# A change to a kernel

A Trainium2 kernel in raw Bass for eight cores. Each change is traced through the code before it is run; then its result is given, and at the end why.

## The inputs

From the reference program:

~~~python
kernel_name = 'mk_macaron_d1_jaxref_4096_cfb55e'
def setup_inputs(seed: int = 0):
    np.random.seed(seed)
    _w = jnp.asarray
    def _L0_attn_setup():
        import jax, jax.numpy as jnp
        import numpy as np
        BH = 32
        BW = 32
        key = jax.random.key(seed)
        k1, k2, k3, k4 = jax.random.split(key, 4)
        B, S, K, N = (2, 2048, 4096, 4096)
        data = jax.random.normal(k1, (B, S, K), dtype=jnp.float32)
        weight = jax.random.normal(k2, (N, K), dtype=jnp.float32) * 0.02
        bias = jax.random.normal(k3, (N,), dtype=jnp.float32) * 0.02
        Nb, Kb = (N // BH, K // BW)
        block_on = jax.random.uniform(k4, (Nb, Kb)) < 0.3
        mask = jnp.repeat(jnp.repeat(block_on, BH, axis=0), BW, axis=1).astype(jnp.int32)
        return {'data': data, 'mask': mask, 'weight': weight, 'bias': bias}
    _L0_attn_in = _L0_attn_setup()
    def _L0_ffn_setup():
        import jax, jax.numpy as jnp
        import numpy as np
        H = 4096
        I = 11008
        B, S = (4, 2048)
        def _dequant(wq, scale):
            return wq.astype(jnp.float32) * scale[:, None]
        key = jax.random.key(seed)
        ks = jax.random.split(key, 7)
        x = jax.random.normal(ks[0], (B, S, H), dtype=jnp.float32)
        gate_wq = jax.random.randint(ks[1], (I, H), -127, 128, dtype=jnp.int32)
        up_wq = jax.random.randint(ks[2], (I, H), -127, 128, dtype=jnp.int32)
        down_wq = jax.random.randint(ks[3], (H, I), -127, 128, dtype=jnp.int32)
        gate_scale = jax.random.uniform(ks[4], (I,), dtype=jnp.float32) * 0.01 + 0.0001
        up_scale = jax.random.uniform(ks[5], (I,), dtype=jnp.float32) * 0.01 + 0.0001
        down_scale = jax.random.uniform(ks[6], (H,), dtype=jnp.float32) * 0.01 + 0.0001
        return {'x': x, 'gate_wq': gate_wq, 'gate_scale': gate_scale, 'up_wq': up_wq, 'up_scale': up_scale, 'down_wq': down_wq, 'down_scale': down_scale}
    _L0_ffn_in = _L0_ffn_setup()
    _d = {
        "L0_attn_data": _L0_attn_in["data"],
        "L0_attn_mask": _L0_attn_in["mask"],
        "L0_attn_weight": _L0_attn_in["weight"],
        "L0_attn_bias": _L0_attn_in["bias"],
        "L0_ffn_gate_wq": _L0_ffn_in["gate_wq"],
        "L0_ffn_gate_scale": _L0_ffn_in["gate_scale"],
        "L0_ffn_up_wq": _L0_ffn_in["up_wq"],
        "L0_ffn_up_scale": _L0_ffn_in["up_scale"],
        "L0_ffn_down_wq": _L0_ffn_in["down_wq"],
        "L0_ffn_down_scale": _L0_ffn_in["down_scale"],
    }
    _x0 = _d["L0_attn_data"]
    _d["L0_attn_data"] = jax.random.normal(jax.random.fold_in(jax.random.key(seed), 1), (1, 8192, 4096), dtype=_x0.dtype)
    del _x0
    return _d
~~~

## The kernel

This version passes the check below. Parts that the changes do not touch are left out, as marked.

~~~python
import numpy as np
import concourse.bass as bass
import concourse.mybir as mybir
from contextlib import ExitStack
from concourse.bass_utils import run_bass_kernel_spmd
F32 = mybir.dt.float32
BF16 = mybir.dt.bfloat16
I8 = mybir.dt.int8
AF = mybir.ActivationFunctionType
ALU = mybir.AluOpType
NCORE = 8
S = 1024
NP = 43
NJ = 16
EPS = 1e-5
NU = 128
WSUM = ((0, 1, ALU.add), (2, 1, ALU.add), (0, 3, ALU.add), (2, 0, ALU.subtract), (3, 1, ALU.subtract))
BLOCKS = ((0, 0), (1, 1), (1, 0), (0, 1))
DPART = (((0, 8), (8, 7)), ((15, 6), (21, 8)), ((29, 8), (37, 6)))
DSLOT = (((0, 0), (0, 8)), ((1, 0), (0, 0)), ((0, 8), (0, 0)))
NEXT = 6
UG = 2 * NP
UD = 3 * NJ
U_D0 = UG
U_AT = UG + UD
U_G1 = U_AT + NJ
U_D1 = U_G1 + UG
U_GU = (0, U_G1)
U_D = (U_D0, U_D1)
NW = 2 * (UG + UD)
BATCH = ((0, 1), (1, 1), (2, 2), (4, 4), (8, 2), (10, 2), (12, 3), (15, 1))
BAT_MID = 5
LNB = 9 * len(BATCH)
UNITS_AT = {}
# ... lines 35 to 42 left out
def order(g, hp):
    return (1, 0) if (g == 1 and hp == NJ - 1) else (0, 1)
def prod(u, half, o):
    return 7 * (2 * u + half) + o + 1
def whalf(n):
    ps, r = divmod(n, NW)
    if r < 2 * UG:
        return ps, U_GU[ps] + r // 2, r % 2, 8
    v, h = divmod(r - 2 * UG, 2)
    g, hp = divmod(v, NJ)
    return ps, U_D[ps] + v, h, DPART[g][order(g, hp)[h]][1]
def build_nc():
    nc = bass.Bass("TRN2", target_bir_lowering=False)
    xin = nc.dram_tensor("xin", [2 * NJ, 128, S], F32, kind="ExternalInput").ap()
    guw = nc.dram_tensor("guw", [NP, 2, 2, 128, 4096], I8, kind="ExternalInput").ap()
    dw = nc.dram_tensor("dw", [NJ, 128, NP * 512], I8, kind="ExternalInput").ap()
    aw = nc.dram_tensor("aw", [NU, 128, 1024], F32, kind="ExternalInput").ap()
    mk = nc.dram_tensor("mk", [128, 128 * 1024], I8, kind="ExternalInput").ap()
    gs = nc.dram_tensor("gs", [128, 2 * NP], F32, kind="ExternalInput").ap()
    us = nc.dram_tensor("us", [128, 2 * NP], F32, kind="ExternalInput").ap()
    ds = nc.dram_tensor("ds", [128, 2 * NJ], F32, kind="ExternalInput").ap()
    bi = nc.dram_tensor("bi", [128, 2 * NJ], F32, kind="ExternalInput").ap()
    yt = nc.dram_tensor("yt", [2 * NJ, 128, S], F32, kind="ExternalOutput").ap()
    xscr = nc.dram_tensor("xscr", [2 * NJ, 128, S], F32, kind="Internal").ap()
    pscr = nc.dram_tensor("pscr", [7, 128, NP, 512], BF16, kind="Internal").ap()
    w7 = nc.dram_tensor("w7", [NJ, 7, 128, NJ, 128], BF16, kind="Internal").ap()
    bmd = nc.dram_tensor("bmd", [128, 128], BF16, kind="Internal").ap()
    with ExitStack() as ctx:
        E = ctx.enter_context
        opA = E(nc.sbuf_tensor("opA", [128, 7, NJ, 512], BF16))
        wreg = E(nc.sbuf_tensor("wreg", [128, 13312], BF16))
        R = E(nc.sbuf_tensor("R", [128, 32768], BF16))
        scmb = E(nc.sbuf_tensor("scmb", [128, 2 * NP], F32))
        hds = E(nc.sbuf_tensor("hds", [128, 2 * NJ], F32))
        nhds = E(nc.sbuf_tensor("nhds", [128, 2 * NJ], F32))
        bi_s = E(nc.sbuf_tensor("bi_s", [128, 2 * NJ], F32))
        ones = E(nc.sbuf_tensor("ones", [128, 32], BF16))
        onesf = E(nc.sbuf_tensor("onesf", [128, 128], F32))
        sqm = E(nc.sbuf_tensor("sqm", [128, S], BF16))
        stx = E(nc.sbuf_tensor("stx", [128, S], BF16))
        ps = E(nc.psum_tensor("ps", [128, 8, 512], F32))
        def sem(name):
            return E(nc.semaphore("s_" + name))
# ... lines 86 to 89 left out
        product = sem("product")
        bank = [sem(f"bank{o}") for o in range(7)]
        x_ld = [sem(f"x_ld{j}") for j in range(NJ)]
        sq_done = sem("sq_done")
        sq_used = sem("sq_used")
        st_done = sem("st_done")
        mean_mm = sem("mean_mm")
        e2_mm = sem("e2_mm")
        mean_ev = sem("mean_ev")
        e2_ev = sem("e2_ev")
        ln_b = sem("ln_b")
        r2_step = sem("r2_step")
        rs_done = sem("rs_done")
        p_mul = sem("p_mul")
        p_sc = sem("p_sc")
        p_cmb = sem("p_cmb")
        p_out = [sem("p_out0"), sem("p_out1")]
        p_in = [[sem(f"p_in{h}_{o}") for o in range(7)] for h in range(2)]
        x_in = [sem("x_in0"), sem("x_in1")]
        x_out = [sem("x_out0"), sem("x_out1")]
        y_out = [sem("y_out0"), sem("y_out1")]
        mk_in = [sem("mk_in0"), sem("mk_in1")]
        mk_sum = sem("mk_sum")
        bm_done = sem("bm_done")
        bm_out = sem("bm_out")
        bm_in = sem("bm_in")
        aw_in = [sem("aw_in0"), sem("aw_in1")]
        wm_done = sem("wm_done")
        wm_cmb = sem("wm_cmb")
        wm_out = [sem("wm_out0"), sem("wm_out1")]
        w7_in = [sem(f"w7_in{s}") for s in range(13)]
        c_mul = sem("c_mul")
        x_add = sem("x_add")
        block = E(nc.Block())
        r2 = R[:, 0:2048].bitcast(F32)
        xbf = R[:, 2048:32768].rearrange("p (s n) -> p s n", n=S)
        cg = R[:, 2048:6144].bitcast(F32).rearrange("p (c n) -> p c n", c=4)
        cu = R[:, 6144:10240].bitcast(F32).rearrange("p (c n) -> p c n", c=4)
        pst = R[:, 10240:17408].rearrange("p (b o n) -> p b o n", b=2, o=7)
        ptmp = R[:, 17408:18432].rearrange("p (c n) -> p c n", c=2)
        m2 = R[:, 10240:12288].bitcast(F32)
        awb = R[:, 18432:22528].bitcast(F32).rearrange("p (b n) -> p b n", b=2)
        mkb = R[:, 18432:22528].bitcast(I8).rearrange("p (b n) -> p b n", b=2)
# ... lines 133 to 138 left out
        ext = R[:, 2048:23552].rearrange("p (o s n) -> p o s n", o=7, s=NEXT)
        xst = R[:, 24576:32768].bitcast(F32).rearrange("p (b c n) -> p b c n", b=2, c=2)
        cat = R[:, 20480:24576].bitcast(F32).rearrange("p (c n) -> p c n", c=4)
        stf = stx[:, :].bitcast(F32)
# ... lines 143 to 148 left out
        NCONST = 16 * 4
        C11, C12, C21, C22 = 0, 1, 2, 3
        def opnd(g, part, o, k):
            where, s0 = DSLOT[g][part]
            return (ext if where else opA)[:, o, s0 + k, :]
        def seq(ps_, g, hp):
            return 64 * ps_ + 16 * g + hp
        def slots_kept(idx):
            return (0, 22, 18)[idx]
        @block.tensor
        def _(t):
            def mm8(bk, o, n, lhs, rhs, first, end, inc):
                for k in range(n):
                    m = t.matmul(ps[:, bk, :], lhs(k), rhs(k),
                                 start=(first and k == 0), stop=(end and k == n - 1))
                if inc:
                    m.then_inc(product, 1)
            def wtile(n, o, k, cnt):
                if o < 2:
                    return raw[n % 2][:, (o * cnt + k) * 128:(o * cnt + k + 1) * 128]
                return wsum[o - 2][:, k * 128:(k + 1) * 128]
            def wait_weights(n, o):
                if o == 0:
                    t.wait_ge(raw_in[n % 2], 16 * (n // 2 + 1))
                if o >= 2:
                    t.wait_ge(comb, 5 * n + o - 1)
            def stats(m, src):
                t.wait_ge(sq_done, m + 1)
                first, end = m % 32 == 0, m % 32 == 31
                for h in range(2):
                    t.matmul(ps[32 * h:32 * h + 32, 7, :], ones[:, :], src[:, 512 * h:512 * h + 512],
                             start=first, stop=end)
                for h in range(2):
                    mm = t.matmul(ps[64 + 32 * h:96 + 32 * h, 7, :], ones[:, :],
                                  sqm[:, 512 * h:512 * h + 512], start=first, stop=end)
                mm.then_inc(sq_used, 1)
            def stat_src(idx, c):
                return xbf[:, c, :] if c < slots_kept(idx) else stx[:, :]
            def ln_tail(idx, u):
                t.wait_ge(st_done, idx + 1)
                if u:
                    t.wait_ge(bank[5], u)
                    t.wait_ge(bank[6], u)
                for h in range(2):
                    t.matmul(ps[:, 5 + h, :], onesf[32 * h:32 * h + 32, :],
                             stf[32 * h:32 * h + 32, :], start=True, stop=True).then_inc(mean_mm, 1)
                if u:
                    t.wait_ge(bank[3], u)
                    t.wait_ge(bank[4], u)
                for h in range(2):
                    mm = t.matmul(ps[:, 3 + h, :], onesf[64 + 32 * h:96 + 32 * h, :],
                                  stf[64 + 32 * h:96 + 32 * h, :], start=True, stop=True)
                mm.then_inc(e2_mm, 1)
            def chase(idx, u, weight, ready):
                starts = {j: b for b, (j, _) in enumerate(BATCH)}
                for j in range(NJ):
                    if j in starts:
                        t.wait_ge(ln_b, LNB * idx + 9 * (starts[j] + 1))
                    for o in range(7):
                        if j == 0:
                            if u:
                                t.wait_ge(bank[o], u)
                            if o == 3:
                                t.wait_ge(e2_ev, idx + 1)
# ... lines 213 to 220 left out
            def gate_up(ps_):
                n0 = NW * ps_
                chase(2 * ps_, U_GU[ps_], lambda h, o, k: wtile(n0 + h, o, k, 8),
                      lambda h, o: wait_weights(n0 + h, o))
                for q in range(1, UG):
                    u = U_GU[ps_] + q
                    for half in range(2):
                        n = n0 + 2 * q + half
                        for o in range(7):
                            if half == 0:
                                t.wait_ge(bank[o], u)
                            wait_weights(n, o)
                            mm8(o, o, 8, lambda k: wtile(n, o, k, 8),
                                lambda k: opA[:, o, 8 * half + k, :], half == 0, half == 1, True)
            def down(ps_):
                for g in range(3):
                    for hp in range(NJ):
                        u = U_D[ps_] + NJ * g + hp
                        for h2, part in enumerate(order(g, hp)):
                            n = NW * ps_ + 2 * UG + 2 * (NJ * g + hp) + h2
                            cnt = DPART[g][part][1]
                            for o in range(7):
                                if h2 == 0:
                                    t.wait_ge(bank[o], u)
                                if hp == 0:
                                    t.wait_ge(p_in[part][o], 16 * (3 * ps_ + g + 1))
                                wait_weights(n, o)
                                mm8(o, o, cnt, lambda k: wtile(n, o, k, cnt),
                                    lambda k: opnd(g, part, o, k), h2 == 0, h2 == 1, True)
                                if ps_ == 0 and g == 2 and hp and h2 == 0:
                                    if o == 3:
                                        stats(32 + 2 * hp - 2, stat_src(1, 2 * hp - 1))
                                    if o == 5:
                                        stats(32 + 2 * hp - 1, stat_src(1, 2 * hp - 2))
            def attn():
                def ready(h, o):
                    i = 7 * h + o
                    t.wait_ge(w7_in[i % 13], 16 * (i // 13 + 1))
                chase(1, U_AT, lambda h, o, k: ring[(7 * h + o) % 13][:, k, :], ready)
                for a in range(1, NJ):
                    for half in range(2):
                        for o in range(7):
                            i = 14 * a + 7 * half + o
                            if half == 0:
                                t.wait_ge(bank[o], U_AT + a)
                            t.wait_ge(w7_in[i % 13], 16 * (i // 13 + 1))
                            mm8(o, o, 8, lambda k: ring[i % 13][:, k, :],
                                lambda k: opA[:, o, 8 * half + k, :], half == 0, half == 1, True)
                            if half == 0 and o == 6:
                                stats(64 + 2 * a - 2, stat_src(2, 2 * a - 1))
                            if half == 1 and o == 1:
                                stats(64 + 2 * a - 1, stat_src(2, 2 * a - 2))
# ... lines 273 to 288 left out
        def _(v):
            def wsums(n, i):
                cnt = whalf(n)[3]
                if i == 0:
                    v.wait_ge(raw_in[n % 2], 16 * (n // 2 + 1))
                a, b, op = WSUM[i]
                blk = raw[n % 2]
                w = cnt * 128
                v.tensor_tensor(wsum[i][:, 0:w], blk[:, a * w:(a + 1) * w], blk[:, b * w:(b + 1) * w],
                                op=op).then_inc(comb, 1)
            def next_sums(n, u, half, o):
                if o >= 2 and n + 1 < 2 * NW and n + 1 != NW:
                    v.wait_ge(product, prod(u, half, o))
                    wsums(n + 1, o - 2)
            def ln_means(idx):
                for h in range(2):
                    v.wait_ge(mean_mm, 2 * idx + h + 1)
                    if h == 0:
                        v.wait_ge(sq_used, 32 * (idx + 1))
                    v.tensor_copy(sqm[:, 512 * h:512 * h + 512], ps[:, 5 + h, :]).then_inc(mean_ev, 1)
            def one(out, a, b, op):
                return v.tensor_tensor(out, a, b, op=op).then_inc(ln_b, 1)
            def ops(j, cnt, pair, mean, base):
                js = slice(j, j + cnt)
# ... lines 313 to 318 left out
                one(x21, x21, mean[0], ALU.subtract)
                v.wait_ge(ln_b, base + 2)
                one(opA[:, 2, js, :], b2, b5, ALU.add)
                v.wait_ge(ln_b, base + 4)
                one(opA[:, 0, js, :], x12, b5, ALU.subtract)
                one(opA[:, 1, js, :], x21, b2, ALU.subtract)
# ... lines 325 to 345 left out
            def ld_need(idx, j):
                if j == 15:
                    return 32 + 16 * idx
                if idx == 0:
                    return 16
                if idx == 1:
                    return 32 if j >= 11 else 0
                return 48 if j >= 11 else 32 if j >= 9 else 0
            def layernorm_steps(idx):
                v.wait_ge(e2_ev, idx + 1)
                v.tensor_tensor(m2[:, :], sqm[:, :], sqm[:, :], op=ALU.mult).then_inc(r2_step, 1)
                v.wait_ge(r2_step, 3 * idx + 1)
                v.scalar_tensor_tensor(r2[:, :], r2[:, :], EPS, m2[:, :], op0=ALU.add,
                                       op1=ALU.subtract).then_inc(r2_step, 1)
                v.wait_ge(r2_step, 3 * idx + 2)
                v.reciprocal(r2[:, :], r2[:, :]).then_inc(r2_step, 1)
            def fold(u, o, c):
                pb = ps[:, o, :]
                if o == 2:
                    v.wait_ge(bank[0], u + 1)
                    v.wait_ge(bank[1], u + 1)
                    v.tensor_tensor(c[:, C11, :], pb, c[:, C21, :], op=ALU.add)
                    v.tensor_tensor(c[:, C22, :], pb, c[:, C12, :], op=ALU.add).then_inc(bank[2], 1)
                if o == 3:
                    v.wait_ge(bank[2], u + 1)
                    v.tensor_tensor(c[:, C21, :], pb, c[:, C21, :], op=ALU.add)
                    v.tensor_tensor(c[:, C22, :], c[:, C22, :], pb, op=ALU.subtract).then_inc(bank[3], 1)
                if o == 4:
                    v.tensor_tensor(c[:, C12, :], pb, c[:, C12, :], op=ALU.add)
                    v.tensor_tensor(c[:, C11, :], c[:, C11, :], pb, op=ALU.subtract).then_inc(bank[4], 1)
                if o == 5:
                    v.wait_ge(bank[3], u + 1)
                    v.tensor_tensor(c[:, C22, :], pb, c[:, C22, :], op=ALU.add).then_inc(bank[5], 1)
                if o == 6:
                    v.wait_ge(bank[4], u + 1)
                    v.tensor_tensor(c[:, C11, :], pb, c[:, C11, :], op=ALU.add).then_inc(bank[6], 1)
            def p_step(ps_, P, k):
                n = NP * ps_ + P
# ... lines 384 to 388 left out
                if k < 4:
                    if k == 0:
                        v.wait_ge(bank[5], U_GU[ps_] + 2 * P + 2)
                        v.wait_ge(bank[6], U_GU[ps_] + 2 * P + 2)
                    i = 2 * P + (1 if c in (C21, C22) else 0)
                    v.scalar_tensor_tensor(cu[:, c, :], cg[:, c, :], scmb[:, i:i + 1], cu[:, c, :],
                                           op0=ALU.mult, op1=ALU.mult).then_inc(p_mul, 1)
                elif k < 8:
# ... lines 397 to 402 left out
                    v.wait_ge(p_mul, 4 * n + k - 3)
                    v.tensor_tensor(dst[c], cu[:, c, :], r2[:, tok], op=ALU.mult).then_inc(p_sc, 1)
                else:
                    v.wait_ge(p_sc, 4 * n + 4)
                    o, x, y, op = ((0, C12, C22, ALU.subtract), (1, C21, C11, ALU.subtract),
                                   (2, C11, C22, ALU.add), (5, C11, C12, ALU.add),
                                   (6, C21, C22, ALU.add))[k - 8]
                    v.tensor_tensor(p[:, o, :], dst[x], dst[y], op=op).then_inc(p_cmb, 1)
            def mask_unit(m):
                a, jb = divmod(m, 8)
# ... lines 413 to 429 left out
            P_AT = ((0, 1, 2, 3), (), (4, 5), (6, 7), (8, 9), (10, 11), (12,))
            def gate_up(ps_):
                for q in range(UG):
                    u = U_GU[ps_] + q
                    P, up = divmod(q, 2)
                    c = cu if up else cg
                    for half in range(2):
                        n = NW * ps_ + 2 * q + half
                        for o in range(7):
                            if half == 1 and o >= 2:
                                v.wait_ge(product, prod(u, 1, o))
                                fold(u, o, c)
                            if not (q == 0 and half == 0):
                                next_sums(n, u, half, o)
                            if half == 0 and not up and P:
                                for k in P_AT[o]:
                                    p_step(ps_, P - 1, k)
                        if q == 0 and half == 1:
                            layernorm_steps(2 * ps_)
                        if ps_ == 0 and half != up:
                            for m in UNITS_AT.get((P, up), ()):
                                mask_unit(m)
                    if ps_ == 0 and q == RED_Q0 + NU // RED_PER:
                        v.wait_ge(mk_sum, NU)
                        v.tensor_scalar(m01s[:, :], bsum[:, :], 0.0, None, op0=ALU.is_gt).then_inc(bm_done, 1)
            def residual(u, o, b, hp):
                pb = ps[:, o, :]
                x = xst[:, b, :, :]
                tgt = {C11: x[:, 0, 0:512], C12: x[:, 0, 512:1024], C21: x[:, 1, 0:512], C22: x[:, 1, 512:1024]}
                todo = (((C12, 1), (C22, 1)), ((C11, 1), (C21, 1)), ((C11, 1), (C22, 1)), ((C21, 1), (C22, 0)),
                        ((C12, 1), (C11, 0)), ((C22, 1),), ((C11, 1),))[o]
                if o >= 2:
                    v.wait_ge(bank[o - 1], u + 1)
                for i, (c, plus) in enumerate(todo):
                    ch = 2 * hp + (1 if c in (C21, C22) else 0)
                    sc = (hds if plus else nhds)[:, ch:ch + 1]
                    r = v.scalar_tensor_tensor(tgt[c], pb, sc, tgt[c], op0=ALU.mult, op1=ALU.add)
                r.then_inc(bank[o], 1)
            def down(ps_):
                for g in range(3):
                    for hp in range(NJ):
                        u = U_D[ps_] + NJ * g + hp
                        s = seq(ps_, g, hp)
                        for h2 in range(2):
                            n = NW * ps_ + 2 * UG + 2 * (NJ * g + hp) + h2
                            for o in range(7):
                                if h2 == 1:
                                    v.wait_ge(product, prod(u, 1, o))
                                    if o == 0:
                                        v.wait_ge(x_in[s % 2], 16 * (s // 2 + 1))
                                    residual(u, o, s % 2, hp)
                                next_sums(n, u, h2, o)
                                if g == 0 and hp == 0 and h2 == 0:
                                    for k in P_AT[o]:
                                        p_step(ps_, NP - 1, k)
            def attn():
                for a in range(NJ):
                    u = U_AT + a
                    s = 48 + a
                    for o in range(2, 7):
                        v.wait_ge(product, prod(u, 1, o))
                        fold(u, o, cat)
                    if a == 0:
                        layernorm_steps(1)
                        v.wait_ge(rs_done, 1)
                    v.wait_ge(x_in[s % 2], 16 * (s // 2 + 1))
                    for i, c in enumerate((C12, C21, C22, C11)):
                        tok = slice(512, 1024) if c in (C12, C22) else slice(0, 512)
                        if i == 2:
                            v.wait_ge(bank[5], u + 1)
                            v.wait_ge(bank[6], u + 1)
                        v.tensor_tensor(cat[:, c, :], cat[:, c, :], r2[:, tok], op=ALU.mult).then_inc(c_mul, 1)
                    for i, c in enumerate((C12, C21, C22, C11)):
                        ch = 1 if c in (C21, C22) else 0
                        tok = slice(512, 1024) if c in (C12, C22) else slice(0, 512)
                        tgt = xst[:, s % 2, ch, tok]
                        v.wait_ge(c_mul, 4 * a + i + 1)
                        v.scalar_tensor_tensor(tgt, cat[:, c, :], bi_s[:, 2 * a + ch:2 * a + ch + 1], tgt,
                                               op0=ALU.add, op1=ALU.add).then_inc(x_add, 1)
            def first_sums(n):
                for i in range(5):
                    wsums(n, i)
            def consts():
                v.memset(ones[:, :], 1.0).then_inc(consts_ok, 1)
                v.memset(onesf[:, :], 1.0 / (32 * 4096)).then_inc(consts_ok, 1)
                v.wait_ge(consts_in, NCONST)
                v.tensor_tensor(scmb[:, :], gs_s, us_s, op=ALU.mult).then_inc(consts_ok, 1)
                v.tensor_scalar(hds[:, :], ds_s, 0.5, None, op0=ALU.mult).then_inc(consts_ok, 1)
                v.tensor_scalar(nhds[:, :], ds_s, -0.5, None, op0=ALU.mult).then_inc(consts_ok, 1)
                v.wait_ge(consts_ok, 5)
                first_sums(0)
            def after_attn():
                v.wait_ge(product, prod(U_G1 - 1, 1, 6))
                first_sums(NW)
            layernorm(0, 0, 0, consts)
            gate_up(0)
            down(0)
            layernorm(1, None, None, lambda: None)
            attn()
            layernorm(2, NW, U_G1, after_attn)
            gate_up(1)
            down(1)
        @block.scalar
        def _(s):
            def square(m, src):
                s.wait_ge(sq_used, m) if m else None
                s.activation(sqm[:, :], src, AF.Square).then_inc(sq_done, 1)
            def chunk(idx, m, c, src):
                if c >= slots_kept(idx):
                    s.wait_ge(sq_used, m)
                dst = xbf[:, c, :] if c < slots_kept(idx) else stx[:, :]
                s.activation(dst, src, AF.Copy)
                square(m, src)
            def ln_stats(idx):
                s.wait_ge(sq_used, 32 * (idx + 1))
                s.activation(stf[:, :], ps[:, 7, :], AF.Copy).then_inc(st_done, 1)
                s.wait_ge(e2_mm, idx + 1)
                s.activation(r2[:, :], ps[:, 3:5, :].rearrange("p b n -> p (b n)"), AF.Copy).then_inc(e2_ev, 1)
            def first_two(u, c):
                s.wait_ge(product, prod(u, 1, 0))
                s.activation(c[:, C12, :], ps[:, 0, :], AF.Copy).then_inc(bank[0], 1)
                s.wait_ge(product, prod(u, 1, 1))
                s.activation(c[:, C21, :], ps[:, 1, :], AF.Copy).then_inc(bank[1], 1)
            def gate_up(ps_):
                for q in range(UG):
                    P, up = divmod(q, 2)
                    n = NP * ps_ + P
                    if n:
                        s.wait_ge(p_sc if up else p_mul, 4 * n)
                    first_two(U_GU[ps_] + q, cu if up else cg)
                    if ps_ == 0 and q >= RED_Q0:
                        for r in range((q - RED_Q0) * RED_PER, min(NU, (q - RED_Q0 + 1) * RED_PER)):
                            ck = r // 4
                            if r % 4 == 0:
                                s.wait_ge(mk_in[ck % 2], 16 * (ck // 2 + 1))
                            if r:
                                s.wait_ge(mk_sum, r)
                            s.activation(junk[:, :], mkb[:, ck % 2, 1024 * (r % 4):1024 * (r % 4 + 1)],
                                         AF.Copy, accum_out=bsum[:, r:r + 1]).then_inc(mk_sum, 1)
            def two_chunks(idx, hp, u, sq_, done):
                x = xst[:, sq_ % 2, :, :]
                m = 32 * idx + 2 * hp
                done(u, 1)
                chunk(idx, m, 2 * hp + 1, x[:, 1, :])
                done(u, 0)
                chunk(idx, m + 1, 2 * hp, x[:, 0, :])
            def bank_done(u, ch):
                s.wait_ge(bank[6 - ch], u + 1)
            def add_done(u, ch):
                s.wait_ge(x_add, 4 * (u - U_AT) + (3 if ch else 4))
            for c in range(32):
                s.wait_ge(x_ld[c // 2], 16)
                square(c, xbf[:, c, :] if c < 30 else R[:, 1024 * (c - 30):1024 * (c - 29)])
            ln_stats(0)
            gate_up(0)
            for hp in range(NJ):
                two_chunks(1, hp, U_D[0] + 2 * NJ + hp, seq(0, 2, hp), bank_done)
            ln_stats(1)
            for a in range(NJ):
                if a:
                    s.wait_ge(x_add, 4 * a)
                first_two(U_AT + a, cat)
                if a == 0:
                    s.wait_ge(r2_step, 6)
                    s.activation(r2[:, :], r2[:, :], AF.Sqrt).then_inc(rs_done, 1)
                two_chunks(2, a, U_AT + a, 48 + a, add_done)
            ln_stats(2)
            gate_up(1)
        @block.gpsimd
        def _(q):
            def load_raw(n):
                ps_, u, half, cnt = whalf(n)
                if n >= 2:
                    _, u2, h2, _ = whalf(n - 2)
                    q.wait_ge(product, prod(u2, h2, 1))
                    q.wait_ge(comb, 5 * (n - 1))
                if NW <= n < NW + 2:
                    q.wait_ge(product, prod(U_G1 - 1, 1, 6))
                if u < U_D[ps_]:
                    P, up = divmod(u - U_GU[ps_], 2)
                    src = guw[P, up, half]
                else:
                    g, hp = divmod(u - U_D[ps_], NJ)
                    P0, _ = DPART[g][order(g, hp)[half]]
                    src = dw[hp, :, 512 * P0:512 * (P0 + cnt)]
                q.dma_start(out=raw[n % 2][:, 0:512 * cnt], in_=src).then_inc(raw_in[n % 2], 16)
            def load_x(j, src, slot):
                dst = xbf[:, slot:slot + 2, :] if slot is not None else R[:, 0:2048].rearrange("p (c n) -> p c n", c=2)
                q.dma_start(out=dst, in_=src[2 * j:2 * j + 2].rearrange("c p s -> p c s")).then_inc(x_ld[j], 16)
            def load_last(idx, src):
                q.wait_ge(ln_b, LNB * idx + 9)
                load_x(15, src, 0)
            def stored(n):
                for b in range(2):
                    q.wait_ge(x_out[b], 16 * (n // 2))
            for j in range(NJ):
                load_x(j, xin, 2 * j if j < 15 else None)
                if j == 7:
                    load_raw(0)
                    load_raw(1)
            load_last(0, xin)
            for n in range(2, NW):
                load_raw(n)
            q.wait_ge(sq_done, 64)
            stored(48)
            for j in range(11, 15):
                load_x(j, xscr, 2 * j)
            load_last(1, xscr)
            load_raw(NW)
            load_raw(NW + 1)
            q.wait_ge(sq_done, 96)
            stored(64)
            for j in range(9, 15):
                load_x(j, xscr, 2 * j)
            load_last(2, xscr)
            for n in range(NW + 2, 2 * NW):
                load_raw(n)
        @block.sync
        def _(y):
            def store_p(ps_, P):
                n = NP * ps_ + P
                y.wait_ge(p_cmb, 5 * (n + 1))
                y.dma_start(out=pscr[:, :, P, :].rearrange("o p n -> p o n"),
                            in_=pst[:, n % 2, :, :]).then_inc(p_out[n % 2], 16)
            def load_p(ps_, g, part, o):
                P0, cnt = DPART[g][part]
                where, s0 = DSLOT[g][part]
                y.dma_start(out=(ext if where else opA)[:, o, s0:s0 + cnt, :],
                            in_=pscr[o, :, P0:P0 + cnt, :]).then_inc(p_in[part][o], 16)
            def load_x(n, src, ch):
                if n >= 2:
                    y.wait_ge(x_out[n % 2], 16 * (n // 2))
                y.dma_start(out=xst[:, n % 2, :, :],
                            in_=src[2 * ch:2 * ch + 2].rearrange("c p s -> p c s")).then_inc(x_in[n % 2], 16)
            def store_x(n, dst, ch, done):
                y.dma_start(out=dst[2 * ch:2 * ch + 2].rearrange("c p s -> p c s"),
                            in_=xst[:, n % 2, :, :]).then_inc(done[n % 2], 16)
            def mk_load(ck):
                if ck >= 2:
                    y.wait_ge(mk_sum, 4 * (ck - 1))
                else:
                    y.wait_ge(ln_b, LNB)
                y.dma_start(out=mkb[:, ck % 2, :], in_=mk[:, 4096 * ck:4096 * (ck + 1)]).then_inc(mk_in[ck % 2], 16)
            def aw_load(m):
                if m >= 2:
                    y.wait_ge(wm_done, m - 1)
                else:
                    y.wait_ge(mk_sum, NU)
                y.dma_start(out=awb[:, m % 2, :], in_=aw[m]).then_inc(aw_in[m % 2], 16)
            def wm_store(m):
                a, jb = divmod(m, 8)
                b = m % 2
                js = slice(2 * jb, 2 * jb + 2)
                blk = wmb[:, b, :].rearrange("p (j k r n) -> p j k r n", j=2, k=2, r=2)
                y.wait_ge(wm_done, m + 1)
                y.dma_start(out=w7[a, 0, :, js, :], in_=blk[:, :, 0, 0, :]).then_inc(wm_out[b], 16)
                y.dma_start(out=w7[a, 1, :, js, :], in_=blk[:, :, 1, 1, :]).then_inc(wm_out[b], 16)
                y.wait_ge(wm_cmb, 5 * (m + 1))
                y.dma_start(out=w7[a, 2:7, :, js, :].rearrange("o p j n -> p o j n"),
                            in_=wm5[:, b, :, :, :]).then_inc(wm_out[b], 16)
            def gate_up(ps_):
                for P in range(NP):
                    if P:
                        store_p(ps_, P - 1)
                    if ps_ == 0:
                        for q in (2 * P, 2 * P + 1):
                            if q >= RED_Q0:
                                for r in range((q - RED_Q0) * RED_PER, min(NU, (q - RED_Q0 + 1) * RED_PER)):
                                    if r % 4 == 0:
                                        mk_load(r // 4)
                            if q == RED_Q0 + NU // RED_PER:
                                y.wait_ge(bm_done, 1)
                                y.dma_start(out=bmd[:, :], in_=m01s[:, :]).then_inc(bm_out, 16)
                                y.wait_ge(bm_out, 16)
                                rows = bmd.rearrange("(k b) n -> b k n", b=4)
                                for b in range(4):
                                    y.dma_start(out=m01[32 * b:32 * b + 32, :, :],
                                                in_=rows[b].unsqueeze(0).broadcast_to([32, 32, 128])
                                                ).then_inc(bm_in, 16)
                                aw_load(0)
                                aw_load(1)
                        for m in UNITS_AT.get((P, 0), []) + UNITS_AT.get((P, 1), []):
                            wm_store(m)
                            if m + 2 < NU:
                                aw_load(m + 2)
            def down(ps_):
                u_last = U_GU[ps_] + UG - 1
                n0 = 64 * ps_
                if ps_ == 0:
                    for b in range(2):
                        y.wait_ge(wm_out[b], 48 * (NU // 2))
                else:
                    y.wait_ge(ln_b, 3 * LNB)
                load_x(n0, xscr if ps_ else xin, 0)
                for part in range(2):
                    for o in range(7):
                        y.wait_ge(product, prod(u_last, part, o))
                        if part == 0 and o == 0:
                            for b in range(2):
                                y.wait_ge(p_out[b], 16 * ((NP * ps_ + NP - b) // 2))
                        load_p(ps_, 0, part, o)
                for g in range(3):
                    for hp in range(NJ):
                        u = U_D[ps_] + NJ * g + hp
                        n = seq(ps_, g, hp)
                        fin = ps_ == 1 and g == 2
                        if g < 2 or hp < NJ - 1:
                            nxt = n + 1
                            if ps_ == 0 and g == 2 and hp:
                                y.wait_ge(sq_done, 32 + 2 * hp)
                            if ps_ == 1 and g == 2 and hp >= 1:
                                y.wait_ge(y_out[nxt % 2], 16 * ((hp + 1) // 2))
                                y.dma_start(out=xst[:, nxt % 2, :, :],
                                            in_=xscr[2 * hp + 2:2 * hp + 4].rearrange("c p s -> p c s")
                                            ).then_inc(x_in[nxt % 2], 16)
                            else:
                                load_x(nxt, xin if (ps_ == 0 and g == 0 and hp < NJ - 1) else xscr, (hp + 1) % NJ)
                        if g == 0 and hp == 0:
                            store_p(ps_, NP - 1)
                        if g < 2 and hp == 1:
                            y.wait_ge(product, prod(u, 0, 6))
                            if g == 0:
                                for b in range(2):
                                    y.wait_ge(p_out[b], 16 * ((NP * ps_ + NP + 1 - b) // 2))
                            for o in range(7):
                                load_p(ps_, g + 1, 0, o)
                        if g < 2 and hp == NJ - 1:
                            for o in range(7):
                                y.wait_ge(product, prod(u, 0, o))
                                load_p(ps_, g + 1, 1, o)
                        y.wait_ge(bank[5], u + 1)
                        y.wait_ge(bank[6], u + 1)
                        store_x(n, yt if fin else xscr, hp, y_out if fin else x_out)
            def attn():
                def w7_load(i):
                    a, r = divmod(i, 14)
                    half, o = divmod(r, 7)
                    if i >= 13:
                        pa, pr = divmod(i - 13, 14)
                        y.wait_ge(product, prod(U_AT + pa, pr // 7, pr % 7))
                    y.dma_start(out=ring[i % 13], in_=w7[a, o, :, 8 * half:8 * half + 8, :]
                                ).then_inc(w7_in[i % 13], 16)
                def put(a):
                    y.wait_ge(x_add, 4 * (a + 1))
                    store_x(48 + a, xscr, a, x_out)
                y.wait_ge(product, prod(U_AT - 1, 1, 6))
                for i in range(14 * NJ):
                    w7_load(i)
                    a, r = divmod(i, 14)
                    if i == 20:
                        y.wait_ge(ln_b, 2 * LNB)
                        load_x(48, xscr, 0)
                        load_x(49, xscr, 1)
                    if r == 9 and a >= 2:
                        put(a - 2)
                        y.wait_ge(sq_done, 64 + 2 * (a - 1))
                        load_x(48 + a, xscr, a)
                for a in (NJ - 2, NJ - 1):
                    put(a)
            for dst, src in ((gs_s, gs), (us_s, us), (ds_s, ds), (bi_s[:, :], bi)):
                y.dma_start(out=dst, in_=src[:, :]).then_inc(consts_in, 16)
            gate_up(0)
            down(0)
            attn()
            gate_up(1)
            down(1)
            for b in range(2):
                y.wait_ge(y_out[b], 16 * (NJ // 2))
    return nc
_NC_CACHE = None
def _get_nc():
    global _NC_CACHE
    if _NC_CACHE is None:
        _NC_CACHE = build_nc()
    return _NC_CACHE
def kernel(L0_attn_data, L0_attn_mask, L0_attn_weight, L0_attn_bias,
           L0_ffn_gate_wq, L0_ffn_gate_scale, L0_ffn_up_wq, L0_ffn_up_scale,
           L0_ffn_down_wq, L0_ffn_down_scale):
    x = np.ascontiguousarray(np.asarray(L0_attn_data, dtype=np.float32)).reshape(8192, 4096)
    mask = np.asarray(L0_attn_mask, dtype=np.int32)
# ... lines 810 to 839 left out
    for c in range(NCORE):
        xs = np.ascontiguousarray(x[c * S:(c + 1) * S, :].T).reshape(2 * NJ, 128, S)
        in_maps.append({"xin": xs, "guw": guw, "dw": dwl, "aw": awl, "mk": mkl,
                        "gs": gs2, "us": us2, "ds": ds2, "bi": bi2})
    res = run_bass_kernel_spmd(nc, in_maps, core_ids=list(range(NCORE)))
    out = np.empty((8192, 4096), np.float32)
    for c in range(NCORE):
        ytc = np.asarray(res.results[c]["yt"])
        out[c * S:(c + 1) * S, :] = ytc.reshape(4096, S).T
    return out.reshape(1, 8192, 4096)
~~~

## The check

Each version is built for the chip and then run in the instruction-level simulator with its race detector on. The run must end, and the outputs must be finite and agree with the reference within bounds. A version can fail by a data race, a semaphore race, a deadlock, NaN or inf, wrong values, a read of memory that it has not written, or a refusal by the build. The simulator fills memory that was never written with NaN and refuses most reads of bytes that still belong to an earlier tile.

## Change 1, to the kernel above

~~~diff
--- before.py
+++ after.py
@@ -108,6 +108,7 @@
         x_in = [sem("x_in0"), sem("x_in1")]
         x_out = [sem("x_out0"), sem("x_out1")]
         y_out = [sem("y_out0"), sem("y_out1")]
+        wm_all = sem("wm_all")
         mk_in = [sem("mk_in0"), sem("mk_in1")]
         mk_sum = sem("mk_sum")
         bm_done = sem("bm_done")
@@ -566,6 +567,41 @@
                                 s.wait_ge(mk_sum, r)
                             s.activation(junk[:, :], mkb[:, ck % 2, 1024 * (r % 4):1024 * (r % 4 + 1)],
                                          AF.Copy, accum_out=bsum[:, r:r + 1]).then_inc(mk_sum, 1)
+            def load_x(n, src, ch):
+                if n >= 2:
+                    s.wait_ge(x_out[n % 2], 16 * (n // 2))
+                s.dma_start(out=xst[:, n % 2, :, :],
+                            in_=src[2 * ch:2 * ch + 2].rearrange("c p s -> p c s")).then_inc(x_in[n % 2], 16)
+            def store_x(n, dst, ch, done):
+                s.dma_start(out=dst[2 * ch:2 * ch + 2].rearrange("c p s -> p c s"),
+                            in_=xst[:, n % 2, :, :]).then_inc(done[n % 2], 16)
+            def down(ps_):
+                if ps_ == 0:
+                    s.wait_ge(wm_all, 1)
+                else:
+                    s.wait_ge(ln_b, 3 * LNB)
+                load_x(64 * ps_, xscr if ps_ else xin, 0)
+                for g in range(3):
+                    for hp in range(NJ):
+                        u = U_D[ps_] + NJ * g + hp
+                        n = seq(ps_, g, hp)
+                        fin = ps_ == 1 and g == 2
+                        if g < 2 or hp < NJ - 1:
+                            if ps_ == 0 and g == 2 and hp:
+                                s.wait_ge(sq_done, 32 + 2 * hp)
+                            if fin and hp >= 1:
+                                s.wait_ge(y_out[(n + 1) % 2], 16 * ((hp + 1) // 2))
+                                s.dma_start(out=xst[:, (n + 1) % 2, :, :],
+                                            in_=xscr[2 * hp + 2:2 * hp + 4].rearrange("c p s -> p c s")
+                                            ).then_inc(x_in[(n + 1) % 2], 16)
+                            else:
+                                load_x(n + 1, xin if (ps_ == 0 and g == 0 and hp < NJ - 1) else xscr, (hp + 1) % NJ)
+                        if ps_ == 0 and g == 2:
+                            two_chunks(1, hp, u, n, bank_done)
+                        else:
+                            s.wait_ge(bank[5], u + 1)
+                            s.wait_ge(bank[6], u + 1)
+                        store_x(n, yt if fin else xscr, hp, y_out if fin else x_out)
             def two_chunks(idx, hp, u, sq_, done):
                 x = xst[:, sq_ % 2, :, :]
                 m = 32 * idx + 2 * hp
@@ -582,9 +618,11 @@
                 square(c, xbf[:, c, :] if c < 30 else R[:, 1024 * (c - 30):1024 * (c - 29)])
             ln_stats(0)
             gate_up(0)
-            for hp in range(NJ):
-                two_chunks(1, hp, U_D[0] + 2 * NJ + hp, seq(0, 2, hp), bank_done)
+            down(0)
             ln_stats(1)
+            s.wait_ge(ln_b, 2 * LNB)
+            load_x(48, xscr, 0)
+            load_x(49, xscr, 1)
             for a in range(NJ):
                 if a:
                     s.wait_ge(x_add, 4 * a)
@@ -593,8 +631,13 @@
                     s.wait_ge(r2_step, 6)
                     s.activation(r2[:, :], r2[:, :], AF.Sqrt).then_inc(rs_done, 1)
                 two_chunks(2, a, U_AT + a, 48 + a, add_done)
+                store_x(48 + a, xscr, a, x_out)
+                if a + 2 < NJ:
+                    s.wait_ge(sq_done, 64 + 2 * (a + 1))
+                    load_x(48 + a + 2, xscr, a + 2)
             ln_stats(2)
             gate_up(1)
+            down(1)
         @block.gpsimd
         def _(q):
             def load_raw(n):
@@ -656,14 +699,6 @@
                 where, s0 = DSLOT[g][part]
                 y.dma_start(out=(ext if where else opA)[:, o, s0:s0 + cnt, :],
                             in_=pscr[o, :, P0:P0 + cnt, :]).then_inc(p_in[part][o], 16)
-            def load_x(n, src, ch):
-                if n >= 2:
-                    y.wait_ge(x_out[n % 2], 16 * (n // 2))
-                y.dma_start(out=xst[:, n % 2, :, :],
-                            in_=src[2 * ch:2 * ch + 2].rearrange("c p s -> p c s")).then_inc(x_in[n % 2], 16)
-            def store_x(n, dst, ch, done):
-                y.dma_start(out=dst[2 * ch:2 * ch + 2].rearrange("c p s -> p c s"),
-                            in_=xst[:, n % 2, :, :]).then_inc(done[n % 2], 16)
             def mk_load(ck):
                 if ck >= 2:
                     y.wait_ge(mk_sum, 4 * (ck - 1))
@@ -714,13 +749,10 @@
                                 aw_load(m + 2)
             def down(ps_):
                 u_last = U_GU[ps_] + UG - 1
-                n0 = 64 * ps_
                 if ps_ == 0:
                     for b in range(2):
                         y.wait_ge(wm_out[b], 48 * (NU // 2))
-                else:
-                    y.wait_ge(ln_b, 3 * LNB)
-                load_x(n0, xscr if ps_ else xin, 0)
+                    y.sem_inc(wm_all, 1)
                 for part in range(2):
                     for o in range(7):
                         y.wait_ge(product, prod(u_last, part, o))
@@ -731,19 +763,6 @@
                 for g in range(3):
                     for hp in range(NJ):
                         u = U_D[ps_] + NJ * g + hp
-                        n = seq(ps_, g, hp)
-                        fin = ps_ == 1 and g == 2
-                        if g < 2 or hp < NJ - 1:
-                            nxt = n + 1
-                            if ps_ == 0 and g == 2 and hp:
-                                y.wait_ge(sq_done, 32 + 2 * hp)
-                            if ps_ == 1 and g == 2 and hp >= 1:
-                                y.wait_ge(y_out[nxt % 2], 16 * ((hp + 1) // 2))
-                                y.dma_start(out=xst[:, nxt % 2, :, :],
-                                            in_=xscr[2 * hp + 2:2 * hp + 4].rearrange("c p s -> p c s")
-                                            ).then_inc(x_in[nxt % 2], 16)
-                            else:
-                                load_x(nxt, xin if (ps_ == 0 and g == 0 and hp < NJ - 1) else xscr, (hp + 1) % NJ)
                         if g == 0 and hp == 0:
                             store_p(ps_, NP - 1)
                         if g < 2 and hp == 1:
@@ -757,9 +776,6 @@
                             for o in range(7):
                                 y.wait_ge(product, prod(u, 0, o))
                                 load_p(ps_, g + 1, 1, o)
-                        y.wait_ge(bank[5], u + 1)
-                        y.wait_ge(bank[6], u + 1)
-                        store_x(n, yt if fin else xscr, hp, y_out if fin else x_out)
             def attn():
                 def w7_load(i):
                     a, r = divmod(i, 14)
@@ -769,23 +785,9 @@
                         y.wait_ge(product, prod(U_AT + pa, pr // 7, pr % 7))
                     y.dma_start(out=ring[i % 13], in_=w7[a, o, :, 8 * half:8 * half + 8, :]
                                 ).then_inc(w7_in[i % 13], 16)
-                def put(a):
-                    y.wait_ge(x_add, 4 * (a + 1))
-                    store_x(48 + a, xscr, a, x_out)
                 y.wait_ge(product, prod(U_AT - 1, 1, 6))
                 for i in range(14 * NJ):
                     w7_load(i)
-                    a, r = divmod(i, 14)
-                    if i == 20:
-                        y.wait_ge(ln_b, 2 * LNB)
-                        load_x(48, xscr, 0)
-                        load_x(49, xscr, 1)
-                    if r == 9 and a >= 2:
-                        put(a - 2)
-                        y.wait_ge(sq_done, 64 + 2 * (a - 1))
-                        load_x(48 + a, xscr, a)
-                for a in (NJ - 2, NJ - 1):
-                    put(a)
             for dst, src in ((gs_s, gs), (us_s, us), (ds_s, ds), (bi_s[:, :], bi)):
                 y.dma_start(out=dst, in_=src[:, :]).then_inc(consts_in, 16)
             gate_up(0)
~~~

### Trace

1. The hunks in order.
 - New semaphore `wm_all`.
 - The scalar block gains `load_x`, `store_x` and `down`, touching `xst`, `xin`, `xscr`, `yt`, `x_in`, `x_out`, `y_out`.
 - The scalar main sequence: `down(0)` replaces the `two_chunks` loop, loads 48 and 49 come before the attention loop, a store and a load come inside it, and `down(1)` ends it.
 - The sync block loses `load_x` and `store_x`, its first residual load, the per-tile loads, bank waits and stores in `down`, and `put` with its loads in `attn`; it gains `y.sem_inc(wm_all, 1)`.

2. `wm_all`: set once by sync after `y.wait_ge(wm_out[b], 48 * (NU // 2))`, and awaited once as `s.wait_ge(wm_all, 1)`. One producer and one value leave no ambiguity. Could load 0 overwrite mask buffers in R[24576:32768]? The aliases there are partly left out. Sync reaches the increment only after `mk_sum` 128, `bm_done`, every `wm_done` and `wm_cmb`, and all mask stores; scalar inherits that. LN 0's reads of slots 22 to 29 are covered, since `mk_load(0)` waits `ln_b` LNB. Sync's gate_up(0) needs `mk_sum` from scalar, which scalar produces in its own gate_up before `down(0)`, so there is no cycle.

3. Legality and names. The Trainium skill's page "DMA: Bandwidth & Descriptors" counts DMAs issued from ACT as HWDGE; these are plain fp32 copies with no cast. Inside the scalar block `s` is the engine and `down` does not rebind it; `two_chunks` and `bank_done` are defined before `down(0)` is called. In sync, the removed `n` and `fin` have no remaining reader in `down`. `sem_inc` is a new builder call; the Trainium skill does not say how it is spelled, but names sem ops as sequencer instructions. Nothing asynchronous needs completing behind it: the stores were awaited first.

4. First trips of `down(0)`. Load 0 fills xst slot 0 from xin. At g=0, hp=0, n=0: load 1 has no x_out wait; scalar waits bank[5] and bank[6] at U_D0+1, then stores 0. At hp=1: load 2 waits x_out[0] ≥ 16, which store 0 gives; store 1 follows. At hp=15: load 16 from xscr chunk 0 waits x_out[0] ≥ 128, all even stores 0 to 14, so chunk 0 is written. The `x_in` count: vector waits 16*(s//2+1), and load n+2 comes only after store n completed, so two loads of one parity are never in flight together.

5. g=2 of pass 0: does a store now sitting behind `two_chunks` close a cycle? Tile hp=1, n=33: load 34 waits sq_done 34 (squares 32 and 33) and x_out[0] ≥ 272 (stores 0 to 32, 17 of them, already issued). `two_chunks` then squares m=34 and m=35. The second needs sq_used ≥ 35, which is `stats(34)`, issued by PE in tile hp=2, h2=0, o=3. PE reaches it with bank[o] ≥ u from vector's residual of tile 1 plus weights from gpsimd and sums from vector. None of that waits on store 33 or on load 35. Vector's residual of tile 2 needs load 34, issued before `two_chunks`. Then store 33 goes out and tile 2 asks for load 35. No cycle.

6. Store readiness there: `bank_done(u,1)` waits bank[5] and `bank_done(u,0)` bank[6], the same two counts as the removed waits. Chunk 1's last residual is C22 at o=5, chunk 0's is C11 at o=6. Overwriting a slot while the squares still read it is closed by `s.wait_ge(sq_done, 32 + 2 * hp)`, a completion wait rather than issue order. At hp=15 the last square needs `stats(62)`; PE's tail lines are left out, but that same square was already awaited by scalar and the store adds no producer PE needs for it.

7. Between `down(0)` and attention: `ln_stats(1)`, then ln_b 2*LNB, then loads 48 and 49. Could LN 1 need scalar work placed after this wait? Its printed needs on other engines are `mean_mm`, behind the `st_done` given in `ln_stats(1)`, `sq_used`, and x_ld loads. Gpsimd's `stored(48)` needs x_out 384 on both parities: stores 46 and 47 are issued before `ln_stats(1)`. Vector calls `layernorm(1, ...)` before `attn()`, so `fold`'s wait on bank[0] from scalar comes only afterwards. The bodies of `layernorm` and `ops` are partly left out, but the former next scalar step, `first_two(U_AT)`, also awaited a product needing all LN batches. Loads 48 and 49 overwrite xbf slots 22 to 29 only after ln_b, and their x_out counts of 24 include stores 32 and 33 that wrote the chunks.

8. Attention, a=0: vector's x_in wait has load 48 behind it. `two_chunks` waits x_add 3 and 4, so both halves are final at store 48. Its second square needs `stats(64)`, in PE tile 1, half 0 after o=6; that needs banks of tile 0 and w7 loads, and sync no longer waits on x at all. Then sq_done 66 (own squares 64, 65), x_out[0] ≥ 400 (25 stores, the 25th being 48), load 50. Vector's tile 1 uses load 49, already issued. At a=7, load 57 waits sq_done 80 and 28 odd stores, the last being 55. At a=13, load 63 is the last; a=14 and 15 only store. Gpsimd's `stored(64)` gets 32 per parity before `ln_stats(2)`.

9. Conflicts in DRAM: gpsimd's LN 1 reads of xscr chunks 22 to 31 precede scalar's attention stores through ln_b 2*LNB; LN 2's reads precede pass 1's stores through ln_b 3*LNB.

10. Sync without its bank waits can run ahead. Ext load at g=0, hp=1 still waits `product` of (u,0,6), and PE took bank[6] ≥ u for that, plus p_out for all 43 blocks, so cg, cu and pst are dead. At g=1, hp=1, opA slots 8 to 13 were last read in g=0, before that product. At hp=15 each o waits its own product; in g=1 `order` makes half 0 part 1, the one replaced. `attn` begins with `product` of (U_AT-1,1,6), after PE's last weight read, and vector's sums precede that. Ring loads from i=13 wait their own product. A suspicion of an early overwrite closes at these lines.

11. Pass 1: load 64 waits x_out[0] ≥ 512 and ln_b 216. In the last g, hp=0 loads 113 after 56 odd stores; hp=1 loads 114 after y_out[0] ≥ 16, the store of hp=0; hp=14 loads 127 after y_out[1] ≥ 112, seven odd stores. Final stores total 8 per parity, matching sync's closing wait of 128.

12. Weighing. Waits moved together with their DMAs, and what sync lost is reached through PE's products. The riskiest new access is store 32+hp behind a square that waits for the next tile; it closes because load n+1 is issued before `two_chunks`. The next is load 0 over mask memory, closed by `wm_all`. The remaining doubt lies in left-out layernorm lines and the `sem_inc` call. The forecast is a pass.

Verdict before the run: it passes the check (chance of passing: 88 in 100).

### Result

The version passed the check. It also gave the right result on a Trainium2 chip.

## Why change 1 passed

A near version failed with a data race:

~~~text
RaceCondition: Single-core race (core 0)
WRITE(R) without proper synchronization with prior op READ(R) which is Activation instruction #404, but this WRITE is only synchronized with Activation instructions through #402. The current op is SDMA packets on HWDGE queue of Activation (qActDynamicHW) engines 0,1,2,3,4,5,6,7,8,9,10,11,12,13,14,15 (#67 on engine 0).
Prior Instruction I-53396 : ACT Activation out=[dt.bfloat16@sqm_set:[[1024, 128], [1, 1024]]] in=[dt.float32@R_set+12288:[[16384, 128], [1, 1024]], 0, 1, 0] func=ActivationFunctionType.Square  update:S[s_sq_done]++1
[cut]
~~~

From that version to this one:

~~~diff
--- before.py
+++ after.py
@@ -588,4 +588,6 @@
                         fin = ps_ == 1 and g == 2
                         if g < 2 or hp < NJ - 1:
+                            if ps_ == 0 and g == 2 and hp:
+                                s.wait_ge(sq_done, 32 + 2 * hp)
                             if fin and hp >= 1:
                                 s.wait_ge(y_out[(n + 1) % 2], 16 * ((hp + 1) // 2))
@@ -632,4 +634,5 @@
                 store_x(48 + a, xscr, a, x_out)
                 if a + 2 < NJ:
+                    s.wait_ge(sq_done, 64 + 2 * (a + 1))
                     load_x(48 + a + 2, xscr, a + 2)
             ln_stats(2)
~~~

The easiest place to break was the reuse of an `xst` slot. Scalar now both issues `load_x` into a slot and runs the `AF.Square` reads of that slot. Sharing a queue does not order the two: the load's bytes are written by the DMA engines, so the earlier activation must be known complete.

`load_x` waits only `x_out[n % 2]`, which shows that the store has read the slot. The squares are a second reader, and the store waits for `bank` or `x_add`, not for them. The lines that cover them are `s.wait_ge(sq_done, 32 + 2 * hp)` for the loads inside g=2 of `down(0)` and, for the loads inside the attention loop, `s.wait_ge(sq_done, 64 + 2 * (a + 1))`. At g=2, hp=1, load 34 waits for 34 squares, so both squares of tile 32 have finished.

The near version lacks exactly these two waits. Its message names a Square reading fp32 from `R` into `sqm`, and a write to `R` from `qActDynamicHW` ordered only through Activation instruction #402, while the read is #404. The offset 12288, counted in fp32 elements, is bf16 element 24576 of `R`, the start of `xst` slot 0, chunk 0. With scalar's activations and DMA starts counted together, #402 and #404 are the two squares of tile 32. Transfer #67, counted from zero, is load 34 at g=2, hp=1, so this pair belongs to the first of the two waits. The first square is ordered only because the second waits for `sq_used`, which PE raises after the first is done. The rule comes from the message, and the Trainium skill's DMA page likewise names the completion semaphore as the ordering a kernel author has.

The trace in hindsight. The forecast was right. Step 6 decided it: "a completion wait rather than issue order", with step 8 for attention. Steps 10 and 11 hold slips that do not change the forecast. In step 10, the load at g=1, hp=1 is `DPART[2][0]` with 8 blocks, so it fills opA slots 8 to 15, not 8 to 13; slot 14 was also last read in g=0 and slot 15 in `gate_up`, so the load is still safe. In step 11, `seq(1, 2, hp)` is 96 + hp, so hp=0 loads 97 after 48 odd stores, hp=1 loads 98 and hp=14 loads 111, not 113 after 56, 114 and 127; its `y_out` counts are right. Recounted: 17 even stores give 272, 25 give 400, 28 odd give 448, 48 odd before load 97 give 768, and 8 final stores per parity give 128. The last step ranked the square's dependency on the next tile and the mask memory as riskiest, above the slot reuse that the near version shows breaking. Steps 2, 6 and 7 rested partly on left-out lines (aliases, PE's tail, `layernorm`); the run settles those, and the `sem_inc` call of step 3.

To carry over. When DMAs move onto the queue of a compute engine that also reads the same buffer, check that each overwriting load still comes after a wait that shows that engine's own reads complete (on their own count, or on one raised after they are done, as `sq_used` is here) or after an explicit drain, since program order and the store's completion do not cover them.
